# A change to a kernel

A Trainium2 kernel in raw Bass. Each change is traced through the code before it is run; then its result is given, and at the end why.

## The inputs

From the reference program:

~~~python
kernel_name = 'mk_recurrent_d1_jaxref_r2_9564ea'
_drawn_inputs = setup_inputs
def setup_inputs(seed: int=0):
    np.random.seed(seed)
    _w = jnp.asarray
    def _L0_attn_setup():
        import jax, jax.numpy as jnp
        import numpy as np
        D_MODEL = 1024
        N_HEADS = 16
        HEAD_DIM = D_MODEL // N_HEADS
        SCALE = HEAD_DIM ** (-0.5)
        key = jax.random.key(seed)
        ks = jax.random.split(key, 9)
        B, L, D = (4, 2048, D_MODEL)
        s = 1.0 / np.sqrt(D)
        inp = {'x': jax.random.normal(ks[0], (B, L, D), dtype=jnp.float32)}
        inp['Wq'] = jax.random.normal(ks[1], (D, D), dtype=jnp.float32) * s
        inp['bq'] = jnp.zeros((D,), dtype=jnp.float32)
        inp['Wk'] = jax.random.normal(ks[2], (D, D), dtype=jnp.float32) * s
        inp['bk'] = jnp.zeros((D,), dtype=jnp.float32)
        inp['Wv'] = jax.random.normal(ks[3], (D, D), dtype=jnp.float32) * s
        inp['bv'] = jnp.zeros((D,), dtype=jnp.float32)
        inp['Wo'] = jax.random.normal(ks[4], (D, D), dtype=jnp.float32) * s
        inp['bo'] = jnp.zeros((D,), dtype=jnp.float32)
        return inp
    _L0_attn_in = _L0_attn_setup()
    def _L0_ffn_setup():
        import jax, jax.numpy as jnp
        import numpy as np
        E = 8
        K = 2
        CAP = 256
        H = 1024
        F = 4096
        key = jax.random.key(seed)
        ks = jax.random.split(key, 6)
        inp = {'hidden_states': jax.random.normal(ks[0], (2, 512, H), jnp.float32), 'router_w': jax.random.normal(ks[1], (E, H), jnp.float32) * (0.01 / np.sqrt(H)), 'w1': jax.random.normal(ks[2], (F, H), jnp.float32) * (1.0 / np.sqrt(H)), 'b1': jax.random.normal(ks[3], (F,), jnp.float32) * 0.01, 'w2': jax.random.normal(ks[4], (H, F), jnp.float32) * (1.0 / np.sqrt(F)), 'b2': jax.random.normal(ks[5], (H,), jnp.float32) * 0.01}
        return inp
    _L0_ffn_in = _L0_ffn_setup()
    _d = {'L0_attn_x': _L0_attn_in['x'], 'L0_attn_Wq': _L0_attn_in['Wq'], 'L0_attn_bq': _L0_attn_in['bq'], 'L0_attn_Wk': _L0_attn_in['Wk'], 'L0_attn_bk': _L0_attn_in['bk'], 'L0_attn_Wv': _L0_attn_in['Wv'], 'L0_attn_bv': _L0_attn_in['bv'], 'L0_attn_Wo': _L0_attn_in['Wo'], 'L0_attn_bo': _L0_attn_in['bo'], 'L0_ffn_router_w': _L0_ffn_in['router_w'], 'L0_ffn_w1': _L0_ffn_in['w1'], 'L0_ffn_b1': _L0_ffn_in['b1'], 'L0_ffn_w2': _L0_ffn_in['w2'], 'L0_ffn_b2': _L0_ffn_in['b2']}
    _x0 = _d['L0_attn_x']
    _d['L0_attn_x'] = jax.random.normal(jax.random.fold_in(jax.random.key(seed), 1), (4, 1024, 1024), dtype=_x0.dtype)
    del _x0
    return _d
def setup_inputs(seed=0):
    import zlib
    import numpy as np
    out = dict(_drawn_inputs(seed))
    spreads = {'L0_attn_bq': (0.0, 0.432),
     'L0_attn_bk': (0.0, 0.333),
     'L0_attn_bv': (0.0, 0.1),
     'L0_attn_bo': (0.0, 2.0)}
    factors = {'L0_ffn_b1': 8.0, 'L0_ffn_b2': 8.0}
    for name, (base, spread) in spreads.items():
        noise = np.random.default_rng([zlib.crc32(name.encode()), seed]).standard_normal(out[name].shape)
        drawn = base * np.exp(spread * noise) if base else spread * noise
        out[name] = jnp.asarray(drawn.astype(out[name].dtype))
    for name, factor in factors.items():
        out[name] = (out[name] * factor).astype(out[name].dtype)
    return out
~~~

## The kernel

This version passes the check below. Parts that the changes do not touch are left out, as marked.

~~~python
from contextlib import ExitStack
import numpy as np
import concourse.bass as bass
from concourse import mybir
F32 = mybir.dt.float32
F16 = mybir.dt.float16
I32 = mybir.dt.int32
U32 = mybir.dt.uint32
ALU = mybir.AluOpType
ACT = mybir.ActivationFunctionType
AX = mybir.AxisListType
ds = bass.ds
# ... lines 13 to 22 left out
CH = D // P
SLOTS = EXPERTS * CAPACITY
SLOT_TILES = SLOTS // P
BLOCK = 512
# ... lines 27 to 49 left out
C11, C12, C21, C22 = range(4)
DOWN_INTO = (C11, C11, C21, C22, C12, C22, C21)
DOWN_STARTS = (True, True, False, False, False, True, False)
class Chain:
    def __init__(self, eng, sem, base=0):
        self.eng, self.sem, self.base, self.n = eng, sem, base, 0
    def step(self, ins):
        ins.then_inc(self.sem, 1)
        self.n += 1
    def wait(self):
        self.eng.wait_ge(self.sem, self.base + self.n)
    def link(self, ins):
        self.step(ins)
        self.wait()
def apart(eng):
    eng.nop(nofuse=True)
def build(nc, x, x_t, w_kv, router, w_up, w_down, b_k, b_v, b_q, b_o, b_1, b_2, out):
    kvs_dram = nc.dram_tensor("kvs_dram", (CH, P, WIDE), F32, kind="Internal").ap()
    s_dram = nc.dram_tensor("s_dram", (SLOT_TILES, P, D), F32, kind="Internal").ap()
    meta_dram = nc.dram_tensor("meta_dram", (SLOTS, 2), I32, kind="Internal").ap()
    xop_dram = nc.dram_tensor("xop_dram", (7, P, 2, 4, BLOCK), F16, kind="Internal").ap()
    xraw_dram = nc.dram_tensor("xraw_dram", (2, P, 2, 4, 2 * BLOCK), F16, kind="Internal").ap()
    up_dram = nc.dram_tensor("up_dram", (2 * GROUPS, 7, P, 2, BLOCK), F16, kind="Internal").ap()
    up_sums = nc.dram_tensor("up_sums", (2 * GROUPS, P, 4, BLOCK), F32, kind="Internal").ap()
    down_sums = nc.dram_tensor("down_sums", (GROUPS, P, 4, 2 * BLOCK), F32, kind="Internal").ap()
    down_dram = nc.dram_tensor("down_dram", (GROUPS, 7, P, 2, 2, BLOCK), F16, kind="Internal").ap()
    x_tiles = x.rearrange("(t p) d -> t p d", p=P)
    win_dram = kvs_dram.rearrange("c p s -> p c s")
    with ExitStack() as ctx:
        def sb(name, shape, dt):
            return ctx.enter_context(nc.sbuf_tensor(name, shape, dt))
        def sem(name):
            return ctx.enter_context(nc.semaphore(name))
        arena = sb("arena", [P, 33 * 1024], F32)
        xnT = sb("xnT", [P, 2, CH, WIDE], F16)
        wkv = arena[:, 0:16 * 1024].bitcast(F16).rearrange("p (q h e) -> p q h e", q=2 * CH, h=2)
        def part(at, n):
            at += 16
            return arena[:, at * 1024:at * 1024 + n * 1024]
        x_in = [part(u, 1) for u in range(2)]
        x_hl = [part(2 + u, 1).bitcast(F16).rearrange("p (h d) -> p h d", h=2) for u in range(2)]
        xT = [part(4 + u, 1).bitcast(F16).rearrange("p (h c t) -> p h c t", h=2, c=CH) for u in range(2)]
        k_raw, k_exp, v_raw = part(6, 1), part(7, 1), part(8, 1)
        kv_hl = part(9, 1).bitcast(F16).rearrange("p (h e) -> p h e", h=2)
        window = [part(10 + u, 1).rearrange("p (c s) -> p c s", c=CH) for u in range(2)]
        bk_row, bv_row = part(12, 1), part(13, 1)
        sum_ring = [part(n, 1).rearrange("p (b n) -> p b n", b=4) for n in (15, 14, 16)]
        acc = arena[:, 0:8192].rearrange("p (t c e) -> p t c e", t=PAIRS, c=4)
        t_stage = arena[:, 0:8192].bitcast(F16).rearrange("p (i h c s) -> p i h c s", i=4, h=2, c=4)
        US, DS = 4, 3
        spare = sb("spare", [P, BLOCK], F32)
        up_stage = [arena[:, 8192 + BLOCK * u:8192 + BLOCK * (u + 1)] for u in range(US - 1)] + [spare[:, :]]
        down_stage = [arena[:, 9728 + 2 * BLOCK * u:9728 + 2 * BLOCK * (u + 1)] for u in range(DS)]
        b_row = arena[:, 12800:12800 + D]
        up_blocks = arena[:, 13824:13824 + 5 * BLOCK].bitcast(F16).rearrange("p (j h n) -> p j h n", j=5, h=2)
        g_ops = arena[:, 16384:16384 + 14 * BLOCK].bitcast(F16).rearrange("p (i c h s) -> p i c h s", i=7, c=2, h=2)
        g_stage = arena[:, 23552:23552 + 6 * BLOCK].rearrange("p (b s) -> p b s", b=6)
        down_ring = arena[:, 26624:26624 + 14 * BLOCK].bitcast(F16).rearrange("p (j c h e) -> p j c h e", j=7, c=2, h=2)
        xnT_f = xnT[:, :, :, :].rearrange("p h c s -> p (h c s)").bitcast(F32)
        xnT_rows = xnT_f.rearrange("p (r s) -> p r s", r=2 * CH)
        HOLE = BLOCK // 2
        KQ = 3
        kvq = [xnT_rows[:, 8 + 2 * u:10 + 2 * u, HOLE:2 * HOLE] for u in range(2)]
        copy_a = xnT_rows[:, 0:8, SLOTS // 2:WIDE // 2]
        copy_b = xnT_rows[:, 8:16, SLOTS // 2:WIDE // 2]
        def up_ring(j):
            if j < 5:
                return up_blocks[:, j, :, :]
            return xnT[:, 0, 2 * (j - 5):2 * (j - 5) + 2, BLOCK:2 * BLOCK]
        X_AT = {"11": (0, 0), "21": (4, 0), "22": (4, BLOCK), "T3": (0, 3 * BLOCK), "T1": (0, 2 * BLOCK),
                "T2": (4, 2 * BLOCK), "T4": (4, 3 * BLOCK)}
        X_NAMES = list(X_AT)
        def x_op(name):
            c, s = X_AT[name]
            return xnT[:, :, c:c + 4, s:s + BLOCK]
        def x_sum(half, s, b):
            if half:
                return t_stage[:, 2 * s + b]
            return x_op((("T1", "T3"), ("T4", "T2"))[s][b])
        UP_AT = {"11": 0, "12": 1, "22": 2, "S1": 0, "S4": 1, "S2": 2, "S3": 3}
# ... lines 130 to 135 stand in the diff
            UNITS += [("up", k, c) for k in (2 * n + 3, 2 * n + 4) if k < 2 * GROUPS for c in range(2)]
        def stored(eng, units):
            for u in range(3):
                last = [i for i in range(units) if i % 3 == u][-1:]
                for i in last:
                    eng.wait_ge(sum_stored[u], 16 * (i // 3 + 1))
        G_STAGE = {"11": 0, "12": 1, "S4": 1, "22": 2, "21": 3, "S3": 3, "S2": 4, "S1": 5}
        def g_block(name):
            return g_stage[:, G_STAGE[name], :]
        def in_rows(a):
            return a.rearrange("p (r s) -> p r s", r=8)
        def in_halves(a):
            return a.rearrange("p (r s) -> p r s", r=2)
        def fs(i, half):
            if half:
                return xnT_rows[:, 4 + i % 4 + 8 * (i // 4), 0:1024]
            return arena[:, 8192 + 1024 * (i % 4):8192 + 1024 * (i % 4 + 1)]
        WL = 7
        def table(at, name_dims, **dims):
            n = int(np.prod(list(dims.values())))
            at += 1024 * CH
            return xnT_f[:, at:at + n].rearrange(name_dims, **dims)
        N4 = TOPK * EXPERTS * TILES
        by_choice = dict(k=TOPK, e=EXPERTS, t=TILES)
        totals = table(0, "p (k e t) -> p k e t", **by_choice)
        running = table(N4, "p (k e t) -> p k e t", **by_choice)
        place = table(2 * N4, "p (k e t) -> p k e t", **by_choice)
        run_mask = table(3 * N4, "p (a t) -> p a t", a=TOPK * EXPERTS, t=TILES)
        top_v = table(4 * N4, "p (t e) -> p t e", t=TILES, e=EXPERTS)
        top_i = table(4 * N4 + 256, "p (t e) -> p t e", t=TILES, e=EXPERTS).bitcast(U32)
        chosen = xnT_f[:, 1024 * CH + 4 * N4 + 512:1024 * CH + 4 * N4 + 768].bitcast(F16)\
            .rearrange("p (k e t) -> p k e t", **by_choice)
        sums_x = table(4 * N4 + 768, "p (t e) -> p t e", t=TILES, e=EXPERTS + 1)
        iota_i = xnT_f[:, 1024 * CH + 4 * N4 + 1100:1024 * CH + 4 * N4 + 1100 + P].bitcast(I32)
        ones_f = xnT_f[:, 1024 * CH + 4 * N4 + 1300:1024 * CH + 4 * N4 + 1300 + P]
        top_f = table(4 * N4 + 1500, "p (k t) -> p k t", k=TOPK, t=TILES)
        by_expert = [xnT_f[:, 12288 + BLOCK * u:12288 + BLOCK * (u + 1)] for u in range(2)]
        meet = xnT_f[:, 13312:13312 + EXPERTS + 1]
        xt_in = [xnT_f[:, 4 * 1024 * u:4 * 1024 * (u + 1)].rearrange("p (c t) -> p c t", c=CH) for u in range(2)]
        kv_stage = [xnT_f[:, 13824 + 1024 * c:13824 + 1024 * (c + 1)] for c in range(3)] + [part(n, 1) for n in (10, 11, 14, 15)]
        kv_first = part(16, 1).bitcast(F16).rearrange("p (h e) -> p h e", h=2)
        x_hl_third = part(14, 1).bitcast(F16).rearrange("p (h d) -> p h d", h=2)
        x_hl_fourth = xnT[:, LO, 5:7, BLOCK:3 * BLOCK]
        ident = sb("ident", [P, P], F16)
        nident = sb("nident", [P, P], F16)
        before = xnT_f[:, 13568:13568 + P // 2].bitcast(F16)
        ones = xnT_f[:, 13632:13632 + P // 2].bitcast(F16)
        iota = spare[:, 0:P]
        select = [spare[:, P * (u + 1):P * (u + 1) + P // 2].bitcast(F16) for u in range(2)]
        upto = [spare[:, P * 3 + P // 2 * u:P * 3 + P // 2 * (u + 1)].bitcast(F16) for u in range(2)]
        rw_f = xnT_f[:, 16896:16896 + CH * GROUP].rearrange("p (c e) -> p c e", c=CH)
        no_sums = xnT_f[:, 17152:17152 + P]
        rw_sum = sb("rw_sum", [P, EXPERTS], F32)
        routing = sb("routing", [P, 2 * TILES * EXPERTS + 2 * TOPK * TILES], F32)
        logits = routing[:, 0:TILES * EXPERTS].rearrange("p (t e) -> p t e", e=EXPERTS)
        small = routing[:, TILES * EXPERTS:2 * TILES * EXPERTS].rearrange("p (n t) -> p n t", t=TILES)
        keep, prob = (routing[:, 2 * TILES * EXPERTS + u * TOPK * TILES:2 * TILES * EXPERTS + (u + 1) * TOPK * TILES]
                      .rearrange("p (k t) -> p k t", k=TOPK) for u in range(2))
        kvq.append(routing[:, 0:BLOCK].rearrange("p (r s) -> p r s", r=2))
        bq_c = sb("bq_c", [P, CH], F32)
        b1_c = sb("b1_c", [P, F // P], F32)
        zero_c = sb("zero_c", [P, 1], F16)
        nothing = part(16, 1)[:, 0:BLOCK // 2]
        rw_in = table(0, "p (c e) -> p c e", c=CH, e=EXPERTS)
        rw_chunks = table(N4, "p (e o) -> p e o", e=EXPERTS, o=1)
        bn = [sb(f"bn{u}", [P, 2, 6], F32) for u in range(2)]
        mv = [sb(f"mv{u}", [P, 2], F32) for u in range(2)]
        act_scratch = sb("act_scratch", [P, 1], F16)
        root = [sb(f"root{u}", [P, 4], F32) for u in range(2)]
        rstd = [sb(f"rstd{u}", [P, 1], F32) for u in range(2)]
        rstd_t = sb("rstd_t", [P, TILES + 2], F32)
        z = sb("z", [P, TILES], F32)
        kept_h = sb("kept_h", [P, TILES], F16)
        rank = sb("rank", [P, TILES + 2], F32)
        rank_kept = sb("rank_kept", [P, TILES + 2], F32)
        slot_i = sb("slot_i", [P, TILES], I32)
        start_i = sb("start_i", [P, TILES + 2], I32)
        loops_f = sb("loops_f", [P, 2], F32)
        loops_i = sb("loops_i", [P, 2], I32)
        meta = sb("meta", [P, TILES, 2], I32)
# ... lines 216 to 239 left out
        sum_loaded, sum_stored = [sem(f"sum_loaded{u}") for u in range(3)], [sem(f"sum_stored{u}") for u in range(3)]
# ... lines 241 to 244 left out
        kv_summed, sums_read = sem("kv_summed"), sem("sums_read")
# ... lines 246 to 353 left out
        def _(sp):
# ... lines 355 to 427 left out
            def turn_after(t, u):
# ... lines 429 to 432 left out
                sp.dma_start(xT[1 - u][:, :, :, :].rearrange("p h c t -> p (h c) t"),
                             x_hl[1 - u][:, :, :].rearrange("p h d -> p (h d)"), transpose=True)\
# ... lines 435 to 449 left out
            def load_up_op(a):
# ... lines 451 to 455 left out
                if name[0] == "S":
                    stored(sp, UNITS.index(("up", k, 1)) + 1)
                src = (up_sums if name[0] == "S" else w_up)[k, :, UP_AT[name], :]
                sp.dma_start(up_at(a), src).then_inc(up_loaded[a % US], 16)
            def load_down_op(d):
# ... lines 461 to 464 left out
                if name[0] == "T":
                    stored(sp, UNITS.index(("down", n, 3)) + 1)
# ... lines 467 to 546 left out
                    save_up(2 * n + 4, (3, 4, 5))
                    save_down(n + 1, (3,))
                    save_up(2 * n + 4, (6,))
                    save_down(n + 1, [j for j in (4, 5, 6) if j not in behind_adds(2 * n + 4)])
                else:
                    save_down(n + 1, (4,))
            for j in range(7):
                sp.wait_ge(up_done, 7 * (2 * GROUPS - 1) + j + 1)
                if j == 0:
                    sp.wait_ge(xsum_saved, 64)
                    sp.wait_ge(x11_saved, 32)
                    sp.wait_ge(xraw_saved, 32)
                name = B_OF[UP[j]]
                c, s = X_AT[name]
                for h in (HI, LO):
                    src = (xop_dram[X_NAMES.index(name), :, h] if name[0] == "T"
                           else xraw_dram[c // 4][:, h, :, s:s + BLOCK])
                    sp.dma_start(x_op(name)[:, h], src).then_inc(x_loaded[j], 16)
                sp.wait_ge(up_saved[j], 16 * (2 * GROUPS - 2))
                sp.dma_start(up_ring(j), up_dram[weights_of(2 * GROUPS), j]).then_inc(up_w[j], 16)
            save_down(GROUPS - 1, (5, 6))
            sp.wait_ge(s_stored, 64)
            load_s(0, range(PAIRS))
            sp.wait_ge(down_added, 14 * (GROUPS - 1))
            load_row(b_2)
            for j in range(7):
                sp.wait_ge(down_saved[j], 16 * GROUPS)
            load_down(GROUPS)
            n0, k0 = GROUPS, 2 * GROUPS
            load_up(k0 + 1)
            load_up(k0 + 2)
            def load_up_again(k):
                if k == 2 * AGAIN:
                    for i in range(PAIRS):
                        sp.wait_ge(fin_stored[i], 32)
                for j in range(7):
                    load_up_op(7 * (2 * GROUPS + k % 2) + j)
            for n in range(n0, STEPS):
                if n < STEPS - 1:
                    (load_up_again if n + 1 == AGAIN else load_up)(2 * n + 3)
                    load_down(n + 1)
                    if n == n0:
                        load_row(b_o)
                    if n < STEPS - 2:
                        (load_up_again if n + 2 == AGAIN else load_up)(2 * n + 4)
                else:
                    sp.wait_ge(up_done, 7 * QUADS)
                    sp.wait_ge(s_stored, 128)
                    load_s(1, range(PAIRS))
            for i in range(HALF_TILES):
                sp.wait_ge(fs_loaded[i], 32)
        @block.gpsimd
        def _(pool):
            ch = Chain(pool, pool_consts)
            nc.gpsimd.memset(rw_f[:, :, EXPERTS:EXPERTS + 1], 1.0)
            ch.step(nc.gpsimd.memset(rw_f[:, :, EXPERTS + 1:GROUP], 0.0))
            ch.step(nc.gpsimd.memset(ones_f, 1.0))
            nc.gpsimd.memset(no_sums, 0.0).then_inc(win_ready, 1)
            nc.gpsimd.memset(ones[:, :], 1.0)
            nc.gpsimd.memset(zero_c[:, :], 0.0)
            nc.gpsimd.memset(nident[:, :], 0.0)
            nc.gpsimd.memset(rstd_t[:, :], 0.0)
            nc.gpsimd.memset(rank[:, TILES:TILES + 2], 0.0)
            nc.gpsimd.memset(rank_kept[:, TILES:TILES + 2], -1.0)
            nc.gpsimd.memset(run_mask[:, :, :], 1.0)
            nc.gpsimd.memset(go_on[:, :], 1.0)
            nc.gpsimd.iota(iota_i, [[1, P]], base=0, channel_multiplier=0)
            nc.gpsimd.iota(meta[:, :, 0], [[P, TILES]], base=0, channel_multiplier=1)
            nc.gpsimd.memset(meta_s[:, :, 0], NO_ROW)
            nc.gpsimd.memset(meta_s[:, :, 1], 0)
            ch.link(nc.gpsimd.memset(ident[:, :], 0.0))
            for t in range(0, TILES + 2, SEQ_TILES):
                nc.gpsimd.memset(go_on[:, t:t + 1], 0.0)
            nc.gpsimd.memset(run_mask[:, :, 0:1], 0.0)
            nc.gpsimd.affine_select(out=before[:, :], in_=ones[:, :], pattern=[[1, P]], compare_op=ALU.is_gt,
                                    fill=0.0, base=0, channel_multiplier=-1)
            ch.link(nc.gpsimd.affine_select(out=ident[:, :], in_=ident[:, :], pattern=[[-1, P]],
                                            compare_op=ALU.not_equal, fill=1.0, base=0,
                                            channel_multiplier=1))
            nc.gpsimd.affine_select(out=nident[:, :], in_=nident[:, :], pattern=[[-1, P]],
# ... lines 627 to 632 stand in the diff
                src = w_up[n] if kind == "up" else w_down[n].rearrange("p (b c) n -> p b (c n)", b=4)
                pool.dma_start(unit_at(u), src[:, :, c * (BLOCK // 2):(c + 1) * (BLOCK // 2)]).then_inc(sum_loaded[u % 3], 16)
            def store_unit(u):
                kind, n, c = UNITS[u]
                to = up_sums[n] if kind == "up" else down_sums[n]
                pool.wait_ge(sum_made, 4 * u + 4)
                pool.dma_start(to[:, :, c * (BLOCK // 2):(c + 1) * (BLOCK // 2)], unit_at(u)).then_inc(sum_stored[u % 3], 16)
            def up_unit(u):
                w11, w12, w22, w21 = (unit_at(u)[:, b, :] for b in range(4))
                pool.wait_ge(sum_loaded[u % 3], 16 * (u // 3 + 1))
                nc.gpsimd.tensor_tensor(w21, w11, w21, ALU.subtract).then_inc(sum_made, 1)
                pool.wait_ge(sum_made, 4 * u + 1)
                nc.gpsimd.tensor_tensor(w22, w22, w21, ALU.subtract).then_inc(sum_made, 1)
                pool.wait_ge(sum_made, 4 * u + 2)
                nc.gpsimd.tensor_tensor(w11, w22, w11, ALU.add).then_inc(sum_made, 1)
                nc.gpsimd.tensor_tensor(w12, w12, w22, ALU.subtract).then_inc(sum_made, 1)
            def down_unit(u):
                w11, w12, w22, w21 = (unit_at(u)[:, b, :] for b in range(4))
                pool.wait_ge(sum_loaded[u % 3], 16 * (u // 3 + 1))
                nc.gpsimd.tensor_tensor(w12, w22, w12, ALU.subtract).then_inc(sum_made, 1)
                pool.wait_ge(sum_made, 4 * u + 1)
                nc.gpsimd.tensor_tensor(w11, w12, w11, ALU.add).then_inc(sum_made, 1)
                pool.wait_ge(sum_made, 4 * u + 2)
                nc.gpsimd.tensor_tensor(w22, w22, w11, ALU.subtract).then_inc(sum_made, 1)
                nc.gpsimd.tensor_tensor(w21, w21, w11, ALU.subtract).then_inc(sum_made, 1)
            def make_unit(u):
                if UNITS[u][0] == "up":
                    up_unit(u)
                else:
                    down_unit(u)
                store_unit(u)
# ... lines 664 to 679 stand in the diff
                for c, added in sums:
                    pool.wait_ge(down_added, 14 * n + added)
                    tile = HALF_TILES * half + PAIRS * (c // 2)
                    e = slice((c % 2) * BLOCK, (c % 2 + 1) * BLOCK)
                    pool.dma_start(s_dram[tile:tile + PAIRS, :, e].rearrange("t p e -> p t e"), acc[:, :, c, :])\
                      .then_inc(s_stored, 16)
            FIRST_SUMS, LAST_SUMS = ((C11, 4), (C12, 10)), ((C22, 12), (C21, 14))
            out_rows = out.rearrange("(n r p) d -> n p r d", n=8, p=8)
            x_rows = x.rearrange("(n r p) d -> n p r d", n=8, p=8)
            pool.wait_ge(meta_ready, 1)
            pool.wait_ge(meta_filled, 16)
            for i, n in enumerate((0, 1, 2, 3, 4, 5, 6, 8)):
                if n > FFN_GROUPS - 1:
                    save_s(FFN_GROUPS - 1, FIRST_SUMS + LAST_SUMS)
                for p in range(8):
                    pool.wait_ge(down_done, 28 * n + 4 * min(p, 6) + 4)
                    if p < 4:
                        t = 4 * i + p
                        pool.indirect_dma_start(
                            meta_dram, bass.IndirectOffsetOnAxis(ap=slot_i[:, t:t + 1].bitcast(U32), axis=0),
                            meta[:, t, :], None, bounds_check=SLOTS - 1, oob_is_err=False).then_inc(meta_stored, 16)
                    pool.dma_start(out_rows[i, p], x_rows[i, p]).then_inc(copied, 16)
                    u = in_time + 2 * i + p // 4
                    if u < len(UNITS):
                        if p % 4 == 0:
                            if u == in_time:
                                pool.wait_ge(xsum_done, 32)
                            else:
                                pool.wait_ge(sum_stored[(u - 1) % 3], 16 * ((u - 1) // 3 + 1))
                            load_unit(u)
                        elif p % 4 == 2:
                            make_unit(u)
            pool.wait_ge(meta_stored, 16 * TILES)
            pool.dma_start(meta_s[:, :, :], meta_dram.rearrange("(t p) c -> p t c", p=P)).then_inc(meta_loaded, 16)
            def add_rows(half, i):
                st = HALF_TILES * half + i
                pool.wait_ge(fin_ready, HALF_TILES + LAST_TILES.index(i) + 1 if half else i + 1)
                pool.indirect_dma_start(
                    out, bass.IndirectOffsetOnAxis(ap=meta_s[:, st, 0:1].bitcast(U32), axis=0), fs(i, half), None,
                    bounds_check=TOKENS - 1, oob_is_err=False, compute_op=ALU.add).then_inc(fin_stored[i % PAIRS], 16)
            pool.wait_ge(meta_loaded, 16)
            pool.wait_ge(copied, 16 * 64)
            for i in range(PAIRS):
                add_rows(0, i)
            for i in range(PAIRS, HALF_TILES):
                pool.wait_ge(fin_stored[i - PAIRS], 16)
                pool.dma_start(fs(i, 0), s_dram[i]).then_inc(fs_loaded[i], 16)
            for i in range(PAIRS, HALF_TILES):
                add_rows(0, i)
            save_s(GROUPS + FFN_GROUPS - 1, FIRST_SUMS + LAST_SUMS)
            pool.wait_ge(up_done, 7 * QUADS)
            pool.wait_ge(s_stored, 128)
            for i in range(PAIRS, HALF_TILES):
                pool.dma_start(fs(i, 1), s_dram[HALF_TILES + i]).then_inc(fs_loaded[i], 16)
            for i in LAST_TILES:
                add_rows(1, i)
            for i in range(PAIRS):
                pool.wait_ge(fin_stored[i], 64)
        @block.scalar
        def _(act):
            act.dma_start(rw_in, router).then_inc(router_loaded, 16)
            def copy(dst, src):
                return nc.scalar.activation(dst, src, ACT.Copy)
            def high_wkv(*qs):
                for q in qs:
                    act.wait_ge(wkv_loaded[q % WL], 16 * (q // WL + 1))
                    nc.scalar.activation(wkv[:, q, HI, :], kv_stage[q % WL], ACT.Copy, scale=WS).then_inc(wkv_hi, 1)
            def high_x(u, n, to):
                act.wait_ge(kx_ready, n)
                nc.scalar.activation(to[:, HI, :], x_in[u], ACT.Copy, scale=XS).then_inc(kxhi_ready, 1)
            def copy_scores(b):
                act.wait_ge(scores_done, b + 1)
                if b >= 2:
                    act.wait_ge(logits_done, b - 1)
                copy(by_expert[b % 2], scores(b % 2)).then_inc(scores_read, 1)
            def copy_turned(t, h):
                act.wait_ge(front_done, turned(t, h))
                copy(xT[t % 2][:, h, :, :], all_chunks(TRANSPOSED[t][h])).then_inc(front_read, 1)
            def copy_kept(t, h, at, src=None):
                act.wait_ge(front_done, kept_in(t, h))
                apart(act)
                copy(xnT[:, h, :, at], all_chunks(src or KEPT[h])).then_inc(front_read, 1)
            def exp_k(t, half):
                act.wait_ge(proj_read, 4 + 4 * t + half + 1)
                act.wait_ge(kv_ready, 2 * t + half + 1)
                e = slice(half * BLOCK, (half + 1) * BLOCK)
                nc.scalar.activation(k_exp[:, e], k_raw[:, e], ACT.Exp)
                nc.scalar.activation(k_raw[:, e], k_raw[:, e], ACT.Relu).then_inc(kexp_ready, 1)
            def high_kv(t, half, to):
                act.wait_ge(kv_ready, 2 + 2 * t + half + 1)
                e = slice(half * BLOCK, (half + 1) * BLOCK)
                nc.scalar.activation(to[:, HI, e], v_raw[:, e], ACT.Copy, scale=KVS).then_inc(kvhi_ready, 1)
            high_wkv(0, 1)
            high_x(0, 1, x_hl[0])
            high_wkv(2)
            copy_scores(0)
            copy_turned(0, HI)
            copy_turned(0, LO)
            high_wkv(3, 4, 5, 6, 7)
            high_x(1, 2, x_hl[1])
            copy_scores(1)
            high_wkv(8)
            copy_turned(1, HI)
            high_wkv(9)
            copy_turned(1, LO)
            exp_k(0, 0)
            exp_k(0, 1)
            high_wkv(10, 11)
            copy_scores(2)
            high_wkv(12, 13, 14)
            copy_scores(3)
            high_wkv(15)
            split_ready(act, 12)
            high_x(0, 3, x_hl_third)
            copy_scores(4)
            copy_scores(5)
            high_kv(0, 0, kv_first)
            high_kv(0, 1, kv_first)
            copy_scores(6)
            exp_k(1, 0)
            copy_scores(7)
            exp_k(1, 1)
            copy_turned(2, HI)
            split_ready(act, 15)
            high_x(1, 4, x_hl_fourth)
            copy_turned(2, LO)
            high_kv(1, 0, kv_hl)
            high_kv(1, 1, kv_hl)
            act.wait_ge(tables_ready, 1)
            copy_kept(0, HI, slice(0, P))
            copy_kept(0, LO, slice(0, P))
            act.wait_ge(tables_ready, 2)
            at = act.value_load(start_i[0:1, 2:3], min_val=0, max_val=SLOTS)
            copy_kept(1, HI, ds(at, P))
            copy_kept(1, LO, ds(at, P))
            exp_k(2, 0)
            at = act.value_load(start_i[0:1, 3:4], min_val=0, max_val=SLOTS)
# ... lines 817 to 830 stand in the diff
            with act.Fori(0, tails) as n:
                at = nc.s_assert_within(kept + n * P, 0, SLOTS)
                for h in (HI, LO):
                    copy(xnT[:, h, :, ds(at, P)], zero_c[:, :].unsqueeze(2).to_broadcast((P, CH, P)))
            copy(act_scratch[:, :], zero_c[:, :]).then_inc(x_filled, 1)
            act.wait_ge(x_filled, 1)
            def tile(t, u):
                exp_k(t, 0)
                at = act.value_load(start_i[0:1, ds(t + 2, 1)], min_val=0, max_val=SLOTS)
                copy_kept(t + 1, HI, ds(at, P), kept_bank(u, HI))
                exp_k(t, 1)
                copy_kept(t + 1, LO, ds(at, P), kept_bank(u, LO))
                high_x(u, t + 3, x_hl[u])
                high_kv(t, 0, kv_hl)
                high_kv(t, 1, kv_hl)
            tile(3, 1)
            pairs = act.value_load(loops_i[0:1, 0:1], min_val=3, max_val=TILES // 2)
            with act.Fori(2, pairs) as g:
                for u in range(2):
                    tile(2 * g + u, u)
            act.wait_ge(biases_loaded, 32)
            def high_x_sum(i):
                half, s, c, b = 1 - i // 16, i % 16 // 8, i % 8 // 2, i % 2
                act.wait_ge(xsum_done, X_ORDER.index(i) + 1)
                nc.scalar.activation(x_sum(half, s, b)[:, HI, c, :], out_bank(2 * c + b), ACT.Copy).then_inc(xsum_hi, 1)
            def high_up(k, j):
                a = split_up(k, j)
                act.wait_ge(up_loaded[a % US], 16 * (a // US + 1))
                if k:
                    act.wait_ge(up_done, 7 * (k - 1) + j + 1)
                    if 2 < k < 2 * GROUPS:
                        act.wait_ge(up_saved[j], 16 * (k - 2))
                nc.scalar.activation(up_ring(j)[:, HI, :], up_at(a), ACT.Copy, scale=WM).then_inc(up_hi, 1)
            def high_down(n, j):
                d = 7 * n + j
                act.wait_ge(down_loaded[d % DS], 16 * (d // DS + 1))
                if n:
                    act.wait_ge(down_done, 28 * (n - 1) + 4 * j + 4)
                    act.wait_ge(down_saved[j], 16 * n)
                elif j == 4:
                    stored(act, len(UNITS) - LATE_UNITS)
                nc.scalar.activation(down_ring[:, j, :, HI, :], down_stage[d % DS].rearrange("p (c n) -> p c n", c=2),
                                     ACT.Copy, scale=WM).then_inc(down_hi, 1)
            def keep_product(k, i, dst, j):
                act.wait_ge(up_done, 7 * k + j + 1)
                src = chain_bank(k)
                nc.scalar.activation(dst, in_rows(src), ACT.Copy).then_inc(copy_ready, 1)
            def keep_p1(k):
                if k:
                    act.wait_ge(quad_sum, 4 * (k - 1) + 3)
                keep_product(k, 0, copy_a, UP.index(1))
            def keep_p16(k):
                if k:
                    act.wait_ge(quad_sum, 4 * (k - 1) + 2)
                keep_product(k, 1, copy_b, UP.index(6))
            def keep_p165(k):
                act.wait_ge(quad_sum, 4 * k + 1)
                keep_product(k, 2, copy_a, UP.index(5))
            KVQS = [(k, i) for k in range(QUADS) if is_attention(k // 2) for i in range(4)]
            KVQ_HALF = len(KVQS) // HALVES
            def load_kvq(a):
                k, i = KVQS[a]
                if a >= KQ:
                    act.wait_ge(ctx_ready, a - KQ + 1)
                name = VALUES[i]
                act.dma_start(kvq[a % KQ], kvs_dram[f_chunk(k, name), :, slots(k, name)]
                              .rearrange("p (r s) -> p r s", r=2)).then_inc(kvq_loaded[a % KQ], 16)
            def load_ahead(k, i):
                a = 4 * attention_quad(k) + i
                ahead = a + KQ - 1
                if a % KVQ_HALF and ahead // KVQ_HALF == a // KVQ_HALF:
                    load_kvq(ahead)
            def value(k, i):
                name = VALUES[i]
                if is_attention(k // 2) and i < 3:
                    load_ahead(k, i)
                if name == "21":
                    act.wait_ge(up_done, 7 * k + UP.index(3) + 1)
                    if k:
                        act.wait_ge(g_lo, made_count(k - 1, "S3"))
# ... lines 911 to 965 left out
            def quad(k):
# ... lines 967 to 1031 left out
                if k % (2 * GROUPS) == 2 * FFN_GROUPS - 2:
                    if half == 0:
# ... lines 1034 to 1036 left out
                        stored(act, len(UNITS))
# ... lines 1038 to 1072 left out
        def _(dve):
# ... lines 1074 to 1179 left out
            low_x(0, 1, x_hl[0])
# ... lines 1181 to 1189 left out
            low_x(1, 2, x_hl[1])
# ... lines 1191 to 1290 left out
            def sums(u, t, last=False):
                dve.wait_ge(kv_summed, t)
# ... lines 1293 to 1305 left out
            def tile(t, u, g):
# ... lines 1307 to 1315 left out
                low_x(u, t + 3, x_hl[u])
# ... lines 1317 to 1340 left out
            low_x(0, 5, x_hl[0])
# ... lines 1342 to 1656 left out
        def _(pe):
# ... lines 1658 to 1712 left out
            turn(0, HI, x_hl[0])
            pe.wait_ge(kxlo_ready, 1)
            turn(0, LO, x_hl[0])
# ... lines 1716 to 1726 left out
            turn(1, HI, x_hl[1])
# ... lines 1728 to 1730 left out
            turn(1, LO, x_hl[1])
# ... lines 1732 to 1792 left out
            def sum_kv(u, par, src=kv_hl):
# ... lines 1794 to 1797 left out
                ins.then_inc(kv_summed, 1)
            def tile(t, u, turns):
# ... lines 1800 to 1806 left out
                keep_x(t + 1, HI, x_hl[1 - u], 1 - u, kept_bank(u, HI))
                project(u, t, 1)
                pe.wait_ge(sums_read, t)
                keep_x(t + 1, LO, x_hl[1 - u], 1 - u, kept_bank(u, LO))
# ... lines 1811 to 1813 left out
            keep_x(0, HI, x_hl[0], 0)
            keep_x(0, LO, x_hl[0], 0)
# ... lines 1816 to 1820 left out
            keep_x(1, HI, x_hl[1], 1)
            project_chunks(0, 2, range(1, 2))
            pe.wait_ge(front_read, kept_in(0, LO))
            keep_x(1, LO, x_hl[1], 1)
# ... lines 1825 to 1857 left out
            keep_x(4, HI, x_hl[0], 0, kept_bank(1, HI))
            project(1, 3, 2)
            pe.wait_ge(sums_read, 3)
            keep_x(4, LO, x_hl[0], 0, kept_bank(1, LO))
# ... lines 1862 to 2023 left out
~~~

## The check

Each version is built for the chip and then run in the instruction-level simulator with its race detector on. The run must end, and the outputs must be finite and agree with the reference within bounds. A version can fail by a data race, a semaphore race, a deadlock, NaN or inf, wrong values, a read of memory that it has not written, or a refusal by the build. The simulator fills memory that was never written with NaN and refuses most reads of bytes that still belong to an earlier tile.

## Change 1, to the kernel above

~~~diff
--- before.py
+++ after.py
@@ -130,6 +130,9 @@
         DOWN_AT = {"11": 0, "22": 2, "21": 3, "T2": 0, "T3": 1, "T1": 2, "T4": 3}
         LATE_UNITS = 12
         late_sums = xnT_rows[:, 8:12, HOLE:2 * HOLE]
+        EARLY_UNITS = 3
+        early_sums = [xnT_rows[:, 0:4, HOLE:2 * HOLE], xnT_rows[:, 0:4, 2 * HOLE:3 * HOLE],
+                      xnT_rows[:, 4:8, HOLE:2 * HOLE]]
         UNITS = [("up", k, c) for k in range(3) for c in range(2)]
         for n in range(GROUPS):
             UNITS += [("down", n, c) for c in range(4)]
@@ -627,6 +630,8 @@
                                     compare_op=ALU.not_equal, fill=-1.0, base=0, channel_multiplier=1).then_inc(const_ready, 1)
             pool.dma_start(meta_dram.rearrange("(p t) c -> p t c", p=P), meta_s[:, :, :]).then_inc(meta_filled, 16)
             def unit_at(u):
+                if u < EARLY_UNITS:
+                    return early_sums[u]
                 return late_sums if u >= len(UNITS) - LATE_UNITS else sum_ring[u % 3]
             def load_unit(u):
                 kind, n, c = UNITS[u]
@@ -664,16 +669,24 @@
             in_time = len(UNITS) - LATE_UNITS
             pool.wait_ge(wkv_ready, 14)
             pool.wait_ge(chosen_ready, TOKEN_BLOCKS)
-            load_unit(0)
+            for u in range(EARLY_UNITS):
+                load_unit(u)
+            make_unit(0)
+            load_unit(EARLY_UNITS)
+            for u in range(1, EARLY_UNITS):
+                make_unit(u)
             pool.wait_ge(front_done, kept_in(2, LO))
-            load_unit(1)
-            for u in range(in_time):
+            load_unit(EARLY_UNITS + 1)
+            pool.wait_ge(sum_stored[0], 16)
+            make_unit(EARLY_UNITS)
+            pool.wait_ge(kv_summed, 1)
+            load_unit(EARLY_UNITS + 2)
+            for u in range(EARLY_UNITS + 1, in_time):
+                if u < 2 * EARLY_UNITS:
+                    pool.wait_ge(sum_stored[u % 3], 16)
                 make_unit(u)
                 if u + 2 < in_time:
-                    if u == 0:
-                        pool.wait_ge(kv_summed, 1)
-                    else:
-                        pool.wait_ge(sum_stored[(u - 1) % 3], 16 * ((u - 1) // 3 + 1))
+                    pool.wait_ge(sum_stored[(u - 1) % 3], 16 * ((u - 1) // 3 + 1))
                     load_unit(u + 2)
             def save_s(n, sums):
                 half = n // GROUPS
@@ -817,14 +830,15 @@
             copy_kept(2, HI, ds(at, P))
             copy_kept(2, LO, ds(at, P))
             exp_k(2, 1)
+            high_x(0, 5, x_hl[0])
             at = act.value_load(start_i[0:1, 4:5], min_val=0, max_val=SLOTS)
             copy_kept(3, HI, ds(at, P), kept_bank(0, HI))
             copy_kept(3, LO, ds(at, P), kept_bank(0, LO))
-            high_x(0, 5, x_hl[0])
             act.wait_ge(kv_summed, 2)
             high_kv(2, 0, kv_hl)
             high_kv(2, 1, kv_hl)
             act.wait_ge(rows_turned[1], 32)
+            stored(act, EARLY_UNITS)
             act.wait_ge(tables_ready, 3)
             kept = act.value_load(start_i[0:1, TILES + 1:TILES + 2], min_val=0, max_val=SLOTS)
             tails = act.value_load(loops_i[0:1, 1:2], min_val=1, max_val=SLOT_TILES + 1)
~~~

### Trace

1. The diff, hunk by hunk.
 - Names: `EARLY_UNITS = 3` and `early_sums`, three views of `xnT_rows`.
 - `unit_at`: units 0, 1, 2 move from `sum_ring` to `early_sums`.
 - Pool start: three loads at once, then units 0 to 5 by hand or with extra waits; touches `sum_loaded`, `sum_stored`, `sum_made`, `front_done`, `kv_summed`.
 - Scalar: `high_x(0, 5, x_hl[0])` goes ahead of `copy_kept(3, ...)`; `stored(act, EARLY_UNITS)` is added before the tails loop.

2. Where are the new bytes? `fs(i, 1)` takes columns 0:1024 of a row, and `copy_a` puts 512 floats into 8 rows, 64 each, from `SLOTS // 2`. This fits SLOTS = 2048, WIDE = 2176 and 1088 floats a row. Block 0 is then at floats 256-512, 1344-1600, 2432-2688, 3520-3776. Block 1 follows each by 256, ending at 4032. Block 2 is rows 4 to 7, from 4608-4864 up to 7872-8128. The three are disjoint and all lie below 8192. Each is [P, 4, 256] fp32, the shape of the DMA source and the one that `unit_at(u)[:, b, :]` indexes, and SBUF is legal for the Pool engine.

3. Which other names own floats below 8192? `table(...)` starts at 1024 * CH = 8192, so the routing tables are clear. `by_expert` starts at 12288, `kv_stage` at 13824, `rw_f` at 16896. `x_hl_fourth` is LO chunks 5 and 6, rows 13 and 14. Only `xt_in`, floats 0 to 8191, and xnT itself overlap.

4. Is `xt_in` still being read when unit 0 is loaded? Pool keeps `pool.wait_ge(chosen_ready, TOKEN_BLOCKS)` ahead of all three loads. Choosing experts for the last block needs its logits, which need `copy_scores(7)`, which waits `scores_done` of 8; scores are the product made from `xt_in`. The incrementing line itself is left out, but a full count of token blocks puts every score read first. That closes the reuse on the printed evidence.

5. Can a packed token tile hit the early blocks while they are in use? `copy_kept` writes 128 fp16 columns at a running start. Tile 0 writes 0-127; tile 1 starts at most at 128; tile 2 at most at 256; tile 3 at most at 384 and ends at 512. Block 0 begins at float 256, fp16 column 512, so tile 3 stops exactly at its edge. Tile 4 may start at 512 and is written in `tile(3, 1)`, after `stored(act, EARLY_UNITS)`. The tails loop, starting at `kept`, also stands after it. The dynamic slices carry `max_val=SLOTS`, but `x_hl_fourth` already sits in columns 512:1536 during such writes, so actual addresses count.

6. What does `stored(act, 3)` wait for? For residues 0, 1, 2 the last units are 0, 1, 2, giving `sum_stored[u] >= 16` each. A completed store follows `sum_made >= 4u + 4`, so the arithmetic has finished and the DMA has read its source. By the Trainium skill's DMA page a full 16 means all data landed, an intermediate count nothing. Full 16 is asked, and the early blocks are free then.

7. Can those 16s be met by another unit's increments? Unit 3 uses `sum_stored[0]`; `pool.wait_ge(sum_stored[0], 16)` precedes `make_unit(3)`, whose store is the next increment. For u = 4 and 5 the branch `u < 2 * EARLY_UNITS` waits `sum_stored[1]` and `sum_stored[2]` for 16 first. No two stores on one semaphore fly together.

8. The load semaphores: units 0, 1, 2 increment `sum_loaded[0..2]`. `load_unit(3)` comes after `make_unit(0)`, which waited `sum_loaded[0] >= 16`. `load_unit(4)` comes after `make_unit(1)`, `load_unit(5)` after `make_unit(2)`. Units 3, 4, 5 then wait 32. One load per semaphore is in flight at any time.

9. The loop by hand. u = 4: make, then wait `sum_stored[0] >= 16 * (3 // 3 + 1) = 32`, then load 6 into `sum_ring[0]`, which unit 3 has left. u = 5: make, wait `sum_stored[1] >= 32`, load 7. u = 6: no early wait; its store needs 32 to have passed on `sum_stored[0]`, which u = 4 waited for. Load 8 waits `sum_stored[2] >= 32`. At the last trips `u + 2 < in_time` stops the loads at in_time - 1, as the old loop did. `sum_made` still climbs by 4 in unit order, and the waits between dependent Pool instructions stay.

10. Do the ring slots keep their guards? Unit 3 in part 15 has `wkv_ready` 14, beyond `kv_stage[6]`'s second use at q = 13. Unit 4 in part 14 (`x_hl_third`) comes after `front_done` of `kept_in(2, LO)`. Unit 5 in part 16 (`kv_first`) comes after `kv_summed` 1. The guards moved from units 0, 1, 2 to 3, 4, 5, with the slots.

11. Does the scalar wait close a cycle? Stores 0 to 2 are issued before Pool waits on `front_done` or `kv_summed`. They need only `wkv_ready`, `chosen_ready` and DMAs, and the scalar work behind those stands well before the new wait. The cycle does not exist.

12. `high_x(0, 5, x_hl[0])` moved up: who still reads `x_hl[0]`? Tile 0 is read by `turn(0, ...)` and `keep_x(0, ...)`, and `copy_kept(0, LO)` waited `front_done` for the last of them. Tiles 1, 2, 3 use `x_hl[1]`, third and fourth. The write is safe at either place. The `front_read` and `kxhi_ready` increments keep their own orders.

13. Could `kx_ready` 5 depend on `copy_kept(3)`? It would take the Vector engine waiting on tensor work beyond the reading of tile 3's banks. Tile 4's x needs its load, from `x_in[0]`, freed by `high_x(0, 3)` and its low half. The vector lines around `low_x(0, 5, ...)` and the SP waits before the transposing DMA are left out; nothing printed shows a dependence.

14. Later readers: SP's `stored(sp, ...)` and `stored(act, len(UNITS) - LATE_UNITS)` use unit indices and counts that are unchanged, and `late_sums` is chosen for the same last twelve units.

15. Weighing: the riskiest new access is the early blocks inside xnT, against `xt_in` before and tile 4 or the tail fill after. `pool.wait_ge(chosen_ready, TOKEN_BLOCKS)` and `stored(act, EARLY_UNITS)` close those. The residual risk is the moved `high_x` against unprinted lines. The forecast is a pass.

Verdict before the run: it passes the check (chance of passing: 85 in 100).

### Result

The version passed the check. It also gave the right result on a Trainium2 chip.

## Why change 1 passed

A near version failed with a semaphore race:

~~~text
SemaphoreRace: Pool (I-2076) waits for semaphore $142 sum_loaded0 >= 16, which can be met by Pool (I-2071) (incremented it to 16) and also by Pool (I-2074) (incremented it to 32): on hardware the wait may pass after either.
~~~

From that version to this one:

~~~diff
--- before.py
+++ after.py
@@ -670,14 +670,19 @@
             pool.wait_ge(wkv_ready, 14)
             pool.wait_ge(chosen_ready, TOKEN_BLOCKS)
-            for u in range(EARLY_UNITS + 1):
+            for u in range(EARLY_UNITS):
                 load_unit(u)
-            for u in range(EARLY_UNITS):
+            make_unit(0)
+            load_unit(EARLY_UNITS)
+            for u in range(1, EARLY_UNITS):
                 make_unit(u)
             pool.wait_ge(front_done, kept_in(2, LO))
             load_unit(EARLY_UNITS + 1)
+            pool.wait_ge(sum_stored[0], 16)
             make_unit(EARLY_UNITS)
             pool.wait_ge(kv_summed, 1)
             load_unit(EARLY_UNITS + 2)
             for u in range(EARLY_UNITS + 1, in_time):
+                if u < 2 * EARLY_UNITS:
+                    pool.wait_ge(sum_stored[u % 3], 16)
                 make_unit(u)
                 if u + 2 < in_time:
~~~

The easiest break is the semaphore count. Units 0 to 2 now own `early_sums`, so unit 3 has a free buffer in `sum_ring[0]`, but units 0 and 3 still share `sum_loaded[0]`. The near version issued `load_unit` for 0 to 3 before any `make_unit`. Its message says the wait for `sum_loaded0 >= 16` can be met by I-2071, which brings it to 16, and by I-2074, which brings it to 32; only loads of units 0, 3, 6 and so on increment that semaphore, so these are the loads of units 0 and 3, and I-2076 is the wait for 16 in `make_unit(0)`. The Trainium skill's DMA page gives the reason: with two DMAs in flight on one semaphore, early engine completions of the later one can fill the count of the earlier.

Here `make_unit(0)` stands before `load_unit(EARLY_UNITS)`, and its `pool.wait_ge(sum_loaded[u % 3], 16 * (u // 3 + 1))` reaches 16 first. Loads 4 and 5 likewise follow `make_unit(1)` and `make_unit(2)`.

The same edit orders the stores: `pool.wait_ge(sum_stored[0], 16)` before `make_unit(EARLY_UNITS)`, and `sum_stored[u % 3]` for units 4 and 5. Without these, and with `load_unit` of unit 3 ahead of `make_unit(0)` as in the near version, `stored(act, EARLY_UNITS)` could take unit 3's increments for unit 0's; the message does not name that pair, and it was not run alone.

The trace in hindsight. Step 8 decided it: `load_unit(3)` follows the wait for 16 on `sum_loaded[0]`. Step 7 closes the stores and step 9 recounts right (32, 32, 32 for loads 6, 7, 8). Step 3 is false: "Only `xt_in`, floats 0 to 8191, and xnT itself overlap". `fs(i, 1)` for i 0 to 3 also covers rows 4 to 7, floats 0 to 1023 of each, over block 2, and `up_ring(5)` and `up_ring(6)` together cover exactly block 0; all are later uses. Step 4 rested on the unprinted increment of `chosen_ready`, and steps 12 and 13 on unprinted vector and SP lines around `low_x(0, 5, x_hl[0])`. The two passing runs show no fault there; the order itself remains unprinted.

To carry over. When extra buffers let DMA loads or stores run further ahead, check the semaphores as well as the buffers: two transfers whose unit numbers agree modulo 3 share one, so where a wait counts only the earlier, the later's increments must be ordered after that wait or after the earlier's increments.
